# A change to a kernel

A Trainium2 kernel in raw Bass. Each change is traced through the code before it is run; then its result is given, and at the end why.

## The inputs

The reference program's inputs, by name, type and shape:

~~~text
x: float32 [6250, 128]
src: int32 [200000]
dst: int32 [200000]
edge_type_200: int32 [200000]
L0_gnn_emb_rel: float32 [200, 128]
L0_gnn_loop_weight: float32 [128, 128]
L0_gnn_attn_fc_w: float32 [128, 384]
L0_gnn_attn_fc2_w: float32 [1, 128]
L1_gnn_rel_embed: float32 [200, 128]
L1_gnn_W_r1: float32 [128, 128]
L1_gnn_W_sl1: float32 [128, 128]
L1_gnn_W_el1: float32 [128, 128]
L1_gnn_W_r2: float32 [128, 128]
L1_gnn_W_sl2: float32 [128, 128]
L1_gnn_W_el2: float32 [128, 128]
~~~

## The kernel

This version passes the check below. Parts that the changes do not touch are left out, as marked.

~~~python
from contextlib import ExitStack, contextmanager
import concourse.bass as bass
from concourse import mybir
F32 = mybir.dt.float32
BF16 = mybir.dt.bfloat16
I32 = mybir.dt.int32
I16 = mybir.dt.int16
ALU = mybir.AluOpType
ACT = mybir.ActivationFunctionType
AX = mybir.AxisListType.X
P = 128
N, D, R, E = 6250, 128, 200, 200000
R2 = R - P
# ... lines 14 to 20 stand in the diff
EP = 125
EW = E // EP
NS = EW // GRAN
HW = 132
CUTS = ((0, 112), (112, EP))
G = 5
KG = N // G
TG = TN // G
GC = 2
GW = GC * P // GRAN
GB = 128
NGB = -(-KG // GB)
KGP = NGB * GB
HI = NT
CW = G * HI
JB = 5
BT = TG // JB
BCH = JB * GC
HGR = 32
NHG = KGP // HGR
HNODES = HGR * G
XP = 25
NXP = NT // XP
# ... lines 44 to 55 stand in the diff
NBMAX = -(-E // WIN)
PADW = -(-(NBMAX * WIN) // P) - E // P + 1
PAD = P * PADW
NODST = 16383.0
GRP = 4
NG = -(-C // GRP)
# ... lines 62 to 67 stand in the diff
for k_ in range(QK):
    SEQ["dr", 0, k_] = len(SEQ)
for t_ in range(NT):
    if t_ + 1 < NT:
        for k_ in range(QK):
            SEQ["dr", t_ + 1, k_] = len(SEQ)
    if t_ == 0:
        for b_ in range(NGB):
            SEQ["idx", b_] = len(SEQ)
    for k_ in range(3 * BT):
# ... lines 78 to 82 left out
    def link(self, ins):
        ins.then_inc(self.sem, 1)
        self.count += 1
        self.eng.wait_ge(self.sem, self.base + self.count)
# ... lines 87 to 96 left out
def build(nc, x, src, dst, etype, emb_rel, loop_w, fc_w, fc2_w, rel_emb, W_r, W_sl, W_el, out):
    ctx = ExitStack()
    with ctx:
        def sb(name, shape, dt=F32):
            return ctx.enter_context(nc.sbuf_tensor(name, shape, dt))
        def sem(name):
            return ctx.enter_context(nc.semaphore(name))
        def dram(name, shape, dt):
            return nc.dram_tensor(name, shape, dt, kind="Internal").ap()
        d16, e16 = dram("dst16", (E,), I16), dram("etype16", (E,), I16)
# ... lines 107 to 117 stand in the diff
            at_[0] = word
        def carve(shape, dt=F32):
            n = 1
            for d_ in shape[1:]:
                n *= d_
            size = n
            n = n if dt in (F32, I32) else -(-n // 2)
            v_ = arena[:, at_[0]:at_[0] + n]
            at_[0] += n
            assert at_[0] <= AW, at_[0]
            if dt != F32:
                v_ = v_.bitcast(dt)[:, 0:size]
            names = "abcd"[:len(shape) - 1]
# ... lines 131 to 204 stand in the diff
        norm = sb("norm", [P, NT])
        iso = sb("iso", [P, NT])
        niso = sb("niso", [P, NT])
# ... lines 208 to 210 left out
        xt = sb("xt", [P, 3, D])
        nT = sb("nT", [P, 2, P])
        idx2 = sb("idx2", [P, 2, 2, TG * GC * 2], BF16)
# ... lines 214 to 234 left out
        Zd = sb("Zd", [P, 2, 4], BF16)
# ... lines 236 to 241 stand in the diff
        iotab = sb("iotab", [P, 256], BF16)
# ... lines 243 to 248 left out
        ident = sb("ident", [P, P])
        identb = sb("identb", [P, P], BF16)
        onesb = sb("onesb", [P, 1], BF16)
        ones = sb("ones", [P, P])
        epst = sb("epst", [P, 1])
        w2 = sb("w2", [P, 1])
        wall = sb("wall", [P, 2, ND3])
        wlp = sb("wlp", [P, D + 2])
        relW = sb("relW", [P, 2, 2, ND3], BF16)
# ... lines 258 to 265 left out
        agg2 = sb("agg2", [P, 2, D])
        endv = sb("endv", [1, 8])
        bank = [ctx.enter_context(nc.psum_tensor(f"bank{i}", [P, 512], F32)) for i in range(8)]
# ... lines 269 to 277 left out
        def s(name):
            if name not in S:
                S[name] = s(spare.pop()) if name.startswith("g_") else sem(name)
            return S[name]
        def seq(*key):
            return SEQ[key]
# ... lines 284 to 321 left out
        def sp_fast(sp):
            def load_lists(t):
                first = sp.value_load(plan_i[0:1, t:t + 1], min_val=0, max_val=E - WIN)
                if t >= 2:
                    sp.wait_ge(s("u_done"), t - 1)
                for a, w in ((src, srcw), (dst, dstw), (etype, etw)):
                    sp.dma_start(w[:, t % 2, :], a[bass.ds(first, WIN)].rearrange("(p c) -> p c", c=C)).then_inc(s("ld_w%d" % (t % 2)), 16)
                sp.dma_start(xt[0:TN, t % 3, :], x[t * TN:(t + 1) * TN]).then_inc(s("ld_xt%d" % (t % 3)), 16)
                return first
            def load_wide(t, first):
                if t >= 1:
                    sp.wait_ge(s("pb"), seq("dr", t - 1, QK - 1) + 1)
                for a, w in ((d16, dB), (e16, eB)):
                    sp.dma_start(w[:], a[bass.ds(first, WIN)].partition_broadcast(P)).then_inc(s("ld_wide"), 16)
            def reshape_terms(t):
                sp.wait_ge(s("ev"), seq("dr", t, QK - 1) + 1)
# ... lines 338 to 340 left out
                sp.wait_ge(s("dr_stored"), 16 * QB * (t + 1))
# ... lines 342 to 347 stand in the diff
            sp.wait_ge(s("st_l16"), 64)
# ... lines 349 to 353 left out
            for a, b in CUTS:
                sp.dma_start(rec[0:E // GRAN].rearrange("(p j) r -> p j r", p=EP)[a:b], recs[a:b]).then_inc(s("st_rec"), 16)
            for t in range(NT):
                if t + 2 < NT:
                    f2 = load_lists(t + 2)
# ... lines 359 to 383 stand in the diff
            pool.iota(thr_i[:], [[TN, NT + 1]], base=0, channel_multiplier=0).then_inc(s("iotas"), 1)
            pool.iota(kcol_i[:], [[CW * GB, NGB]], base=0, channel_multiplier=CW).then_inc(s("iotas"), 1)
            pool.iota(pcol_i[:], [[0, 1]], base=0, channel_multiplier=1).then_inc(s("iotas"), 1)
            pool.memset(ident[:], 0.0).then_inc(s("pool_c"), 1)
# ... lines 388 to 395 left out
            pool.tensor_scalar(d16s[0:EP], dall[0:EP], SHIFT, None, ALU.add).then_inc(s("d16_ready"), 1)
# ... lines 397 to 417 left out
        def act_shared(act):
# ... lines 419 to 425 left out
            for k in range(NXP):
                act.wait_ge(s("ld_x%d" % k), 32)
                act.activation(xs[0:EP, k * XP:(k + 1) * XP, 0:D], xin[0:EP, k * XP:(k + 1) * XP, :], ACT.Copy).then_inc(s("xs_copied"), 1)
        def act_evac(act, n, o, i):
            act.wait_ge(s("pb"), n + 1)
            act.activation(o, i, ACT.Copy).then_inc(s("ev"), 1)
        def act_fast(act):
            def terms(t):
                if t >= 1:
                    act.wait_ge(s("dr_stored"), 16 * QB * t)
                for k in range(QK):
                    n = seq("dr", t, k)
# ... lines 438 to 448 stand in the diff
                    d0 = (j * JB + 2 * i) * G
                    act_evac(act, n, AT[:, :, d0:d0 + w * G], bank[4 + n % NBK][:, 0:w * CW].rearrange("p (d h) -> p h d", h=HI))
# ... lines 451 to 456 stand in the diff
            terms(0)
            types(0)
            for t in range(NT):
# ... lines 460 to 464 left out
                for c in range(C):
                    n = t * C + c
                    if n >= RING:
                        act.wait_ge(s("acc_c"), n - RING + 1)
                    act.activation(hot[:, n % RING, :], hotb[:, c, :], ACT.Copy, scale=wexp[:, c:c + 1]).then_inc(s("wm"), 1)
# ... lines 470 to 512 stand in the diff
        def pe_shared(pe):
            pe.wait_ge(s("ld_att"), 16 * 5)
            pe.matmul(bank[0][:, 0:ND3], w2[:, 0:1].broadcast_to([P, P]), wfc[:], start=True, stop=True).then_inc(s("vb_ps"), 1)
            pe.matmul(bank[1][:, 0:1], wfc[:, D:2 * D], w2[:, 0:1], start=True, stop=True).then_inc(s("vd_ps"), 1)
# ... lines 517 to 522 left out
            pe.matmul(bank[2][0:NHG, 64:65], tri[0:NHG, 0:NHG], pf[0:NHG, HGR:HGR + 1], start=True, stop=True).then_inc(s("base_ps"), 1)
            pe.wait_ge(s("bad_ready"), 1)
            pe.matmul(bank[2][0:1, 128:130], ones[:, 0:1], vsum[:, 0:2], start=True, stop=True).then_inc(s("bad_ps"), 1)
        def pe_fast(pe):
# ... lines 527 to 540 left out
            def terms(t):
                pe.wait_ge(s("hotT_ready"), t + 1)
                for k in range(QK):
                    n = seq("dr", t, k)
                    b_ = before(n)
# ... lines 546 to 552 left out
            def types(t):
                pe.wait_ge(s("hot_ready"), t + 1)
                if t >= 1:
                    pe.wait_ge(s("cte"), 2 * t)
                for c in range(C):
                    pe.matmul(bank[3][:, 0:TN], toh[:, c, 0:P], hotb[:, c, 0:TN], start=(c == 0), stop=(c == C - 1))
                for c in range(C):
                    r = pe.matmul(bank[3][0:R2, TN:2 * TN], toh[:, c, P:R], hotb[:, c, 0:TN], start=(c == 0), stop=(c == C - 1))
# ... lines 561 to 571 stand in the diff
                for i in range(3):
                    n = seq("cnt", t, 3 * j + i)
                    b_ = before(n)
                    for gi in range(2 * i, min(2 * i + 2, JB)):
                        for c in range(GC):
# ... lines 577 to 582 stand in the diff
            self_out(0)
            pe.wait_ge(s("relT_c"), 1)
            for k in range(2):
                pe.matmul(bank[4 + k][:, 0:D], relT[:, 0:P], wall[:, k, 2 * D:ND3], start=True, stop=True)
                pe.matmul(bank[4 + k][0:R2, D:2 * D], relT[:, P:R], wall[:, k, 2 * D:ND3], start=True, stop=True).then_inc(s("relW_ps"), 1)
            pe.wait_ge(s("relW_used"), 1)
            terms(0)
# ... lines 590 to 596 stand in the diff
                pe.matmul(bank[0][0:1, 0:P], lf[:, C - 1:C], ident[:], start=True, stop=True)
                pe.matmul(bank[0][0:1, P:2 * P], lm_in[:, 0:1], ident[:], start=True, stop=True).then_inc(s("th_ps"), 1)
# ... lines 599 to 601 left out
                pe.matmul(bank[0][:, 2 * P:2 * P + 1], cfb[0:1, 0, :], ones[0:1, 0:1], start=True, stop=True)
# ... lines 603 to 608 stand in the diff
                    r = pe.matmul(bank[2][0:TN, 0:D + 2], hot[:, n % RING, 0:TN], rows[:, q, c, 0:D + 2], start=(c == 0), stop=(c == C - 1))
# ... lines 610 to 612 left out
                if t == 0:
                    types(1)
                    for b in range(NGB):
                        n = seq("idx", b)
                        pe.wait_ge(s("recc_ready"), b + 1)
                        b_ = before(n)
                        for m in range(2 * GC):
                            r = pe.transpose(b_[:, m * P:(m + 1) * P], recc[:, b % 2, m // GC, (m % GC) * P:(m % GC + 1) * P], ident[:])
# ... lines 621 to 679 stand in the diff
            v.memset(epst[:], EPS)
            v.memset(Kx[:], -BIG)
# ... lines 682 to 687 stand in the diff
            v.memset(xs[:, :, D + 1:D + 2], 1.0)
            v.memset(xs[:, :, D + 2:HW], 0.0)
# ... lines 690 to 763 left out
        def dve_fast(v, link):
# ... lines 765 to 785 left out
            def matches(out_, list_, two):
                shape = [P, WIN // 2, 2]
                return v.tensor_tensor(out_.rearrange("p (j t) -> p j t", t=2), list_.rearrange("p (j t) -> p j t", t=2),
# ... lines 789 to 795 stand in the diff
                v.tensor_tensor(rowl[0:1, 0:P - 1], rowd[0:1, 0, 1:P], rowd[0:1, 1, 0:P - 1], ALU.subtract)
# ... lines 797 to 826 left out
            def weights(t):
# ... lines 828 to 843 left out
                link(v.scalar_tensor_tensor(M[:], LS[:], cc[:, 1:2], M[:], ALU.add, ALU.max))
# ... lines 845 to 866 stand in the diff
                c0 = j * BCH * 2
                for kind, o in ((0, ohm), (1, ohl)):
                    r = paired(o[:, n % 2, :, :], idx2[:, t % 2, kind, c0:c0 + BCH * 2].rearrange("p (c t) -> p c t", t=2), BCH)
                r.then_inc(s("oh"), 1)
            def records():
# ... lines 872 to 884 left out
                v.scalar_tensor_tensor(recs[0:EP, :, 0:GRAN], dall[0:EP].rearrange("p (j r) -> p j r", r=GRAN), float(HI),
                                       a.rearrange("p (j r) -> p j r", r=GRAN), ALU.mult, ALU.add).then_inc(s("recs_ready"), 1)
# ... lines 887 to 890 left out
            terms(0)
# ... lines 892 to 897 stand in the diff
                    finalize(0)
                    prepare_edges(1)
                    for b in range(NGB):
                        v.wait_ge(s("ld_rec%d" % b), 16)
                        if b >= 2:
                            v.wait_ge(s("pb"), seq("idx", b - 2) + 1)
# ... lines 904 to 907 left out
                        r.then_inc(s("recc_ready"), 1)
# ... lines 909 to 991 stand in the diff
        here(0)
# ... lines 993 to 1202 left out
        def dve_general(v):
            gc = [0]
            def link(ins):
                ins.then_inc(s("g_seq"), 1)
                gc[0] += 1
                v.wait_ge(s("g_seq"), gc[0])
# ... lines 1209 to 1259 left out
            r1, r2 = g_small[:, 12:14], g_small[:, 14:16]
# ... lines 1261 to 1291 left out
            with v.Fori(0, NBMAX) as b:
# ... lines 1293 to 1308 left out
                with v.Fori(0, NT) as i:
                    one = bass.ds(i, 1)
                    mrun, bt = g_mrun[:, one], g_ssd[:, one, 1:2].rearrange("p a f -> p (a f)")
                    acc = g_acc[:, one, 0:D + 2].rearrange("p a f -> p (a f)")
# ... lines 1313 to 1381 left out
            for k in (1, 2):
# ... lines 1383 to 1411 left out
                with v.Fori(0, NT) as i:
# ... lines 1413 to 1421 left out
                    o0, o1, yt = tmp[0:TN, 0, :], tmp[0:TN, 1, :], g_acc[0:TN, one, 0:D].rearrange("p a f -> p (a f)")
# ... lines 1423 to 1443 left out
        def _(sp):
# ... lines 1445 to 1452 left out
        def _(pool):
# ... lines 1454 to 1461 left out
        def _(act):
# ... lines 1463 to 1470 left out
        def _(pe):
# ... lines 1472 to 1479 left out
        def _(v):
# ... lines 1481 to 1508 left out
~~~

## The check

Each version is built for the chip and then run in the instruction-level simulator with its race detector on. The run must end, and the outputs must be finite and agree with the reference within bounds. A version can fail by a data race, a semaphore race, a deadlock, NaN or inf, wrong values, a read of memory that it has not written, or a refusal by the build. The simulator fills memory that was never written with NaN and refuses most reads of bytes that still belong to an earlier tile.

## Change 1, to the kernel above

~~~diff
--- before.py
+++ after.py
@@ -14,7 +14,7 @@
 TN = 125
 NT = N // TN
 PAIRS = NT // 2
-C = 34
+C = 33
 HC = C // 2
 WIN = C * P
 GRAN = 32
@@ -44,12 +44,13 @@
 QB = 4
 QK = 4
 QW = WIN // (QB * QK)
-RING = 17
+RING = 12
 BIG = 1e30
 SHIFT = 128.0
 NBK = 2
-RD = 5
-HH = HI // 2
+RD = 4
+HS = HI + 2
+HH = HS // 2
 ND3 = 3 * D
 SLOPE = (1.0 / 8.0 + 1.0 / 3.0) / 2.0
 EPS = 1e-5
@@ -62,6 +63,17 @@
 TGRP = 8
 NTG = -(-C // TGRP)
 L0_LINKS = 37
+PIECES = []
+for t_ in range(NT - 1):
+    for h_ in range(t_ + 1, HI, HH):
+        PIECES.append((0, t_, h_, min(h_ + HH, HI)))
+LOWER = len(PIECES)
+for t_ in range(NT):
+    PIECES += [(1, t_, 0, HH), (1, t_, HH, HS)]
+PIECES_TO = []
+for m_, (k_, t_, h_, e_) in enumerate(PIECES):
+    if e_ == (HI if k_ == 0 else HS):
+        PIECES_TO.append(m_ + 1)
 assert EP * EW == E and NS * GRAN == EW and NT * TN == N and KG * G == N and TG * G == TN and BT * JB == TG
 assert QB * QK * QW == WIN and QW % C == 0 and CW <= 256 and NXP * XP == NT and NBMAX * WIN <= E + PAD
 SEQ = {}
@@ -107,11 +119,12 @@
         rec = dram("edge_records", (E // GRAN + 6, 2 * GRAN), F32)
         starts = dram("group_starts", (KGP + 8,), F32)
         drs = dram("edge_terms", (2, 3, WIN), F32)
-        counts = dram("counts", (NT, P, HI * TN), BF16)
+        counts = dram("counts", (NT, P, HS * TN), BF16)
+        x1d = dram("dense_input", (N, D), F32)
         rows0 = dram("rows0", (N, HW), F32)
         srcp, dstp, etp = (dram(n, (E + PAD,), I32) for n in ("src_padded", "dst_padded", "etype_padded"))
         table = [dram("rows_general", (N, HW), F32), dram("rows1", (N, D), F32), dram("rows2", (N, D), F32)]
-        AW = 46460
+        AW = 46464
         arena = sb("arena", [P, AW])
         at_ = [0]
         def here(word):
@@ -131,74 +144,86 @@
             if len(names) > 1:
                 v_ = v_.rearrange("p (%s) -> p %s" % (" ".join(names), " ".join(names)), **dict(zip(names[1:], shape[2:])))
             return v_
-        y = carve([P, NT, D])
-        CT = carve([P, 2, N], BF16)
-        L0_AT = at_[0]
+        hs0 = carve([P, NT, ND3], BF16)
+        acc = carve([P, NT, D])
+        ROWS_AT = at_[0]
         rows = carve([P, 2, C, HW])
         hot = carve([P, RING, P])
+        HOTB_AT = at_[0]
         hotb = carve([P, C, P], BF16)
         toh = carve([P, C, R], BF16)
+        LIST_AT = at_[0]
         dB = carve([P, WIN], I16)
         eB = carve([P, WIN], I16)
         tohT0 = carve([P, WIN], BF16)
         drow = carve([P, QK, QW])
-        REC_AT = at_[0]
+        AT_AT = at_[0]
         AT = carve([P, HI, TN], BF16)
+        OHM_AT = at_[0]
         ohm = carve([P, 2, BCH, CW], BF16)
         ohl = carve([P, 2, BCH, P], BF16)
-        idx = carve([P, 2 * GC, KGP], BF16)
+        ctb = carve([P, 2, 2, TN], BF16)
+        yr = carve([P, 2, D])
         hotT, tohT1 = dB.bitcast(BF16), eB.bitcast(BF16)
-        here(REC_AT)
-        recw = carve([P, NGB, GW, 2 * GRAN])
-        recc = carve([P, 2, 2, GW * GRAN])
-        assert at_[0] <= REC_AT + 3125 + 2500 + 1280
-        here(REC_AT)
+        here(0)
+        xs = carve([P, NT, HW])
         dall = carve([P, EW], I32)
-        srcl = carve([P, EW], I32)
-        ET_AT = at_[0]
-        etl = carve([P, EW], I32)
-        d16s = carve([P, EW], I16)
-        e16s = carve([P, EW], I16)
-        ohh = carve([P, NS, NHG], BF16)
-        olt = carve([P, NS, HGR + 2], BF16)
-        vb = carve([P, ND3])
+        wfc = carve([P, ND3])
+        embr = carve([P, 2, D])
+        relr = carve([P, 2, D])
+        relT = carve([P, R])
+        assert at_[0] <= 9600
+        here(9600)
         smp = carve([P, 4, NS])
         pf = carve([P, HGR + 2])
         tst = carve([P, 4, NT + 2])
         tri = carve([P, P])
         iota = carve([P, 256])
-        assert at_[0] <= REC_AT + 9465
-        here(ET_AT)
+        vb = carve([P, ND3])
+        IDX_AT = 16000 - 2 * KGP
+        SRC_AT = at_[0]
+        srcl = carve([P, EW], I32)
+        REC_AT = at_[0]
+        etl = carve([P, EW], I32)
+        d16s = carve([P, EW], I16)
+        e16s = carve([P, EW], I16)
+        assert at_[0] <= 16000
+        here(REC_AT)
         recs = carve([P, NS, 2 * GRAN])
-        assert at_[0] <= ET_AT + 3200
-        here(L0_AT)
-        xin = carve([P, NT, D])
-        here(L0_AT + 4488)
+        assert at_[0] <= REC_AT + 3200
+        here(IDX_AT)
+        idx = carve([P, KGP, 2 * GC], BF16)
+        here(1536)
         lo = carve([P, EW])
         q_i = lo.bitcast(I32)
         qf = carve([P, EW])
-        wfc = carve([P, ND3])
-        embr = carve([P, 2, D])
-        relr = carve([P, 2, D])
-        relT = carve([P, R])
-        assert at_[0] <= L0_AT + 8976
-        here(L0_AT + 8976)
         off = carve([P, EW])
-        here(L0_AT + 8976)
+        here(1536)
+        recw = carve([P, NGB, GW, 2 * GRAN])
+        recc = carve([P, 2, 2, GW * GRAN])
+        assert at_[0] <= 8200
+        here(ROWS_AT)
+        xin = carve([P, NT, D])
         prod = carve([P, XP, D])
-        here(L0_AT + 8976)
+        here(HOTB_AT)
+        viol = carve([P, EW])
+        here(AT_AT)
         iota_i = carve([P, 256], I32)
         thr_i = carve([P, NT + 1], I32)
         pcol_i = carve([P, 1], I32)
         kcol_i = carve([P, NGB], I32)
-        here(L0_AT + 8976 + 400)
-        viol = carve([P, EW])
-        here(0)
-        xs = carve([P, NT, HW])
-        here(L0_AT)
-        hs = [carve([P, NT, ND3], BF16) for _ in range(2)]
-        res = carve([P, NT, D])
+        here(OHM_AT)
+        ohh = carve([P, NS, NHG], BF16)
+        olt = carve([P, NS, HGR + 2], BF16)
+        here(ROWS_AT)
+        hs1 = carve([P, NT, ND3], BF16)
+        hs = [hs0, hs1]
+        here(HOTB_AT)
+        h1r = carve([P, 4, D])
+        yo = carve([P, 4, D])
+        here(LIST_AT)
         ring = carve([P, RD, HH, TN], BF16)
+        assert at_[0] <= AT_AT
         mv = sb("mv", [P, NT, 2])
         rstd = sb("rstd", [P, NT])
         degs = sb("degs", [P, NT])
@@ -236,6 +261,7 @@
         Zr = sb("Zr", [P, 2, 4], BF16)
         dpart = sb("dpart", [P, 4])
         fin = sb("fin", [P, 8])
+        nv = sb("nv", [P, 3, 2])
         stat = sb("stat", [P, 6])
         tmp = sb("tmp", [P, 2, D])
         slt = sb("slt", [P, 2, D])
@@ -342,6 +368,21 @@
                 if t >= 1:
                     sp.wait_ge(s("dr_summed"), t)
                 sp.dma_start(drw[:], drs[t % 2].rearrange("j (p c) -> p j c", c=C)).then_inc(s("ld_dr"), 16)
+            def store_counts(t):
+                sp.wait_ge(s("ev"), seq("cnt", t, 3 * BT - 1) + 1)
+                sp.dma_start(counts[t][:, 0:HI * TN], AT[:, :, :].rearrange("p h d -> p (h d)")).then_inc(s("at_stored"), 16)
+                sp.wait_ge(s("cte"), 2 * t + 2)
+                sp.dma_start(counts[t][:, HI * TN:HS * TN], ctb[:, t % 2, :, :].rearrange("p h d -> p (h d)")).then_inc(s("at_stored"), 16)
+            def store_x1(t):
+                sp.wait_ge(s("x1_ready"), t + 1)
+                sp.dma_start(x1d[t * TN:(t + 1) * TN], yr[0:TN, t % 2, :]).then_inc(s("x1_stored"), 16)
+            def load_piece(m):
+                k, t, h0, h1 = PIECES[m]
+                sp.wait_ge(s("at_stored"), 32 * (t + 1))
+                if m >= RD:
+                    sp.wait_ge(s("piece_done"), m - RD + 1)
+                sp.dma_start(ring[:, m % RD, 0:h1 - h0, :].rearrange("p h d -> p (h d)"), counts[t][:, h0 * TN:h1 * TN])\
+                    .then_inc(s("ring%d" % (m % RD)), 16)
             sp.wait_ge(s("pad_ready"), 1)
             sp.dma_start(rec[E // GRAN:E // GRAN + 6], agg2[0:6, 0, 0:2 * GRAN]).then_inc(s("st_rec"), 16)
             f0 = load_lists(0)
@@ -359,25 +400,33 @@
                     load_wide(t + 2, f2)
                 if t + 1 < NT:
                     reshape_terms(t + 1)
-                sp.wait_ge(s("ev"), seq("cnt", t, 3 * BT - 1) + 1)
-                sp.dma_start(counts[t], AT[:, :, :].rearrange("p h d -> p (h d)")).then_inc(s("at_stored"), 16)
-            sp.wait_ge(s("l0_done"), 1)
-            sp.wait_ge(s("at_stored"), 16 * NT)
-            for k in range(2):
-                for t in range(NT):
-                    n = k * NT + t
-                    for f in range(2):
-                        m = 2 * n + f
-                        if m >= RD:
-                            sp.wait_ge(s("half_done"), m - RD + 1)
-                        sp.dma_start(ring[:, m % RD, :, :].rearrange("p h d -> p (h d)"), counts[t][:, f * HH * TN:(f + 1) * HH * TN])\
-                            .then_inc(s("ring%d" % (m % RD)), 16)
-                    if k == 1 and t >= 2:
-                        sp.wait_ge(s("o_ready"), t - 1)
-                        sp.dma_start(out[(t - 2) * TN:(t - 1) * TN], y[0:TN, t - 2, :]).then_inc(s("out_stored"), 16)
+                else:
+                    for m in range(RD):
+                        load_piece(m)
+                store_x1(t)
+                store_counts(t)
+            def load_x1(t):
+                if t >= 3:
+                    sp.wait_ge(s("x1_used"), t - 2)
+                sp.dma_start(xt[0:TN, t % 3, :], x1d[t * TN:(t + 1) * TN]).then_inc(s("ld_x1%d" % (t % 3)), 16)
+            def store_out(t):
+                sp.wait_ge(s("o_ready"), t + 1)
+                sp.dma_start(out[t * TN:(t + 1) * TN], yo[0:TN, t % 4, :]).then_inc(s("out_stored"), 16)
+            for m in range(RD, LOWER):
+                load_piece(m)
+            sp.wait_ge(s("x1_stored"), 16 * NT)
+            for t in range(3):
+                load_x1(t)
+            for t in range(NT):
+                for m in (LOWER + 2 * t, LOWER + 2 * t + 1):
+                    if m >= RD:
+                        load_piece(m)
+                if t >= 2:
+                    store_out(t - 2)
+                    if t + 1 < NT:
+                        load_x1(t + 1)
             for t in (NT - 2, NT - 1):
-                sp.wait_ge(s("o_ready"), t + 1)
-                sp.dma_start(out[t * TN:(t + 1) * TN], y[0:TN, t, :]).then_inc(s("out_stored"), 16)
+                store_out(t)
             sp.wait_ge(s("out_stored"), 16 * NT)
         def pool_shared(pool):
             pool.iota(iota_i[:], [[1, 256]], base=0, channel_multiplier=0).then_inc(s("iotas"), 1)
@@ -438,11 +487,15 @@
                     act_evac(act, n, drow[0:99, k, :], bank[4 + n % NBK][0:99, 0:QW])
             def types(t):
                 act.wait_ge(s("ct_done"), t + 1)
-                act.activation(CT[:, 0, t * TN:(t + 1) * TN], bank[3][:, 0:TN], ACT.Copy).then_inc(s("cte"), 1)
-                act.activation(CT[0:R2, 1, t * TN:(t + 1) * TN], bank[3][0:R2, TN:2 * TN], ACT.Copy).then_inc(s("cte"), 1)
+                if t >= 2:
+                    act.wait_ge(s("at_stored"), 32 * (t - 1))
+                    act.wait_ge(s("pd0"), t - 1)
+                act.activation(ctb[:, t % 2, 0, :], bank[3][:, 0:TN], ACT.Copy).then_inc(s("cte"), 1)
+                act.activation(ctb[0:R2, t % 2, 1, :], bank[3][0:R2, TN:2 * TN], ACT.Copy).then_inc(s("cte"), 1)
             def batch(t, j):
                 if j == 0 and t >= 1:
-                    act.wait_ge(s("at_stored"), 16 * t)
+                    act.wait_ge(s("at_stored"), 32 * t)
+                    act.wait_ge(s("pd0"), t)
                 for i in range(3):
                     n = seq("cnt", t, 3 * j + i)
                     w = 2 if i < 2 else 1
@@ -451,6 +504,27 @@
             def self_in(t):
                 act.wait_ge(s("xT"), t + 1)
                 act.activation(nT[:, 0, 0:TN], bank[1][:, 0:TN], ACT.Copy).then_inc(s("xTc"), 1)
+            def roots(t):
+                act.wait_ge(s("var"), t + 1)
+                act.activation(nv[0:TN, 1, :], nv[0:TN, 0, :], ACT.Sqrt).then_inc(s("rs1"), 1)
+            def node_t(n):
+                act.wait_ge(s("hT"), n + 1)
+                if n < NT:
+                    act.activation(nT[:, 1, 0:TN], bank[6][:, ND3:ND3 + TN], ACT.Copy).then_inc(s("hTc"), 1)
+                else:
+                    act.activation(nT[:, n % 2, 0:TN], bank[n % 2][:, 0:TN], ACT.Copy).then_inc(s("hTc"), 1)
+            def node_a(k, t):
+                n = k * NT + t
+                b_ = bank[6] if k == 0 else bank[2 + n % 2]
+                act.wait_ge(s("nm"), n + 1)
+                act.activation(hs[k][0:TN, t, 0:D], b_[0:TN, 2 * D:ND3], ACT.Copy).then_inc(s("h0"), 1)
+                if n >= 2:
+                    act.wait_ge(s("res_set"), n - 1)
+                act.activation(slt[0:TN, n % 2, :], b_[0:TN, D:2 * D], ACT.Copy, scale=niso[0:TN, t:t + 1]).then_inc(s("h0"), 1)
+            def node_b(k, t):
+                n = k * NT + t
+                act.wait_ge(s("r1"), n + 1)
+                act.activation(hs[k][0:TN, t, D:2 * D], tmp[0:TN, n % 2, :], ACT.Copy).then_inc(s("h1"), 1)
             act.wait_ge(s("relT_ps"), 1)
             act.activation(relT[:], bank[2][:, 0:R], ACT.Copy).then_inc(s("relT_c"), 1)
             self_in(0)
@@ -470,43 +544,34 @@
                 if t + 1 < NT:
                     terms(t + 1)
                 if t == 0:
+                    roots(0)
                     types(1)
                     for b in range(NGB):
                         n = seq("idx", b)
-                        act_evac(act, n, idx[:, :, b * GB:(b + 1) * GB], bank[4 + n % NBK][:, :].rearrange("p (m g) -> p m g", g=GB))
+                        act_evac(act, n, idx[:, b * GB:(b + 1) * GB, :], bank[4 + n % NBK][:, :].rearrange("p (m g) -> p g m", g=GB))
                     for j in range(BT):
                         batch(0, j)
+                    node_t(0)
+                    node_a(0, 0)
+                    node_b(0, 0)
                 else:
                     for j in range(2):
                         batch(t, j)
+                    roots(t)
                     if t + 1 < NT:
                         types(t + 1)
-                    for j in range(2, BT):
-                        batch(t, j)
-            act.wait_ge(s("var"), 2)
-            act.activation(rstd[0:TN], mv[0:TN, :, 1], ACT.Sqrt, bias=epst[0:TN, 0:1]).then_inc(s("rs"), 1)
-            act.activation(norm[0:TN], degs[0:TN], ACT.Sqrt).then_inc(s("rs"), 1)
-            act.wait_ge(s("at_stored"), 16 * NT)
-            def node_t(n):
-                act.wait_ge(s("hT"), n + 1)
-                act.activation(nT[:, n % 2, 0:TN], bank[n % 2][:, 0:TN], ACT.Copy).then_inc(s("hTc"), 1)
-            def node_s(k, t):
-                n = k * NT + t
-                act.wait_ge(s("nm"), n + 1)
-                act.activation(hs[k][0:TN, t, 0:D], bank[2 + n % 2][0:TN, 2 * D:ND3], ACT.Copy).then_inc(s("h0"), 1)
-                if n >= 2:
-                    act.wait_ge(s("res_set"), n - 1)
-                act.activation(slt[0:TN, n % 2, :], bank[2 + n % 2][0:TN, D:2 * D], ACT.Copy, scale=niso[0:TN, t:t + 1]).then_inc(s("h0"), 1)
-                act.wait_ge(s("r1"), n + 1)
-                act.activation(hs[k][0:TN, t, D:2 * D], tmp[0:TN, n % 2, :], ACT.Copy).then_inc(s("h1"), 1)
+                    node_t(t)
+                    batch(t, 2)
+                    node_a(0, t)
+                    batch(t, 3)
+                    node_b(0, t)
+                    batch(t, 4)
+            node_t(NT)
             for t in range(NT):
-                node_t(t)
-                if t >= 1:
-                    node_s(0, t - 1)
-            node_s(0, NT - 1)
-            for t in range(NT):
-                node_t(NT + t)
-                node_s(1, t)
+                if t + 1 < NT:
+                    node_t(NT + t + 1)
+                node_a(1, t)
+                node_b(1, t)
             for t in range(NT):
                 act.wait_ge(s("var2"), t + 1)
                 act.activation(rstd[0:TN, t:t + 1], mv[0:TN, t, 1:2], ACT.Sqrt, bias=epst[0:TN, 0:1]).then_inc(s("rs2"), 1)
@@ -561,11 +626,9 @@
                 r.then_inc(s("ct_done"), 1)
             def degree(t):
                 pe.wait_ge(s("cte"), 2 * t + 2)
-                o = bank[3][0:TN, 2 * P + t:2 * P + t + 1]
-                pe.matmul(o, CT[:, 0, t * TN:(t + 1) * TN], onesb[:, 0:1], start=True, stop=False)
-                r = pe.matmul(o, CT[0:R2, 1, t * TN:(t + 1) * TN], onesb[0:R2, 0:1], start=False, stop=True)
-                if t == NT - 1:
-                    r.then_inc(s("deg_ps"), 1)
+                o = bank[2][0:TN, D + 2:D + 3]
+                pe.matmul(o, ctb[:, t % 2, 0, :], onesb[:, 0:1], start=True, stop=False)
+                pe.matmul(o, ctb[0:R2, t % 2, 1, :], onesb[0:R2, 0:1], start=False, stop=True)
             def batch(t, j):
                 pe.wait_ge(s("oh"), BT * t + j + 1)
                 sl = (BT * t + j) % 2
@@ -577,6 +640,23 @@
                             r = pe.matmul(b_[:, (gi - 2 * i) * CW:(gi - 2 * i + 1) * CW], ohl[:, sl, gi * GC + c, :], ohm[:, sl, gi * GC + c, :],
                                           start=(c == 0), stop=(c == GC - 1))
                     r.then_inc(s("pb"), 1)
+            def x1_in(t):
+                pe.wait_ge(s("x1_ready"), t + 1)
+                if t >= 1:
+                    pe.wait_ge(s("row_read"), t)
+                pe.transpose(bank[6][:, ND3:ND3 + TN], yr[0:TN, t % 2, :], ident[0:TN, 0:TN]).then_inc(s("hT"), 1)
+            def x1_node(t):
+                pe.wait_ge(s("hTc"), t + 1)
+                pe.matmul(bank[6][0:TN, 0:ND3], nT[:, 1, 0:TN], wall[:, 0, :], start=True, stop=True).then_inc(s("nm"), 1)
+            def row(t):
+                pe.wait_ge(s("ev"), seq("cnt", t, 3 * BT - 1) + 1)
+                pe.wait_ge(s("h0"), 2 * t + 2)
+                pe.wait_ge(s("hs_ready"), t + 1)
+                o = bank[6][0:TN, 0:ND3]
+                for h in range(t + 1):
+                    pe.matmul(o, AT[0:TN, h, :], hs0[0:TN, h, :], start=(h == 0), stop=False)
+                pe.matmul(o, ctb[:, t % 2, 0, :], relW[:, 0, 0, :], start=False, stop=False)
+                pe.matmul(o, ctb[0:R2, t % 2, 1, :], relW[0:R2, 0, 1, :], start=False, stop=True).then_inc(s("pd0"), 1)
             pe.transpose(bank[2][:, 0:P], relr[:, 0, :], ident[:])
             pe.transpose(bank[2][:, P:R], relr[0:R2, 1, :], ident[0:R2, 0:R2]).then_inc(s("relT_ps"), 1)
             self_in(0)
@@ -590,7 +670,6 @@
             types(0)
             for t in range(NT):
                 q = t % 2
-                degree(t)
                 if t + 1 < NT:
                     self_in(t + 1)
                 pe.wait_ge(s("th_ready"), t + 1)
@@ -603,6 +682,7 @@
                 pe.matmul(bank[0][:, 2 * P + 1:2 * P + 2], cfb[0:1, 1, :], ones[0:1, 0:1], start=True, stop=True).then_inc(s("cf_ps"), 1)
                 if t >= 1:
                     pe.wait_ge(s("fin"), t)
+                degree(t)
                 for c in range(C):
                     n = t * C + c
                     pe.wait_ge(s("wm"), n + 1)
@@ -621,59 +701,61 @@
                         r.then_inc(s("pb"), 1)
                     for j in range(BT):
                         batch(0, j)
+                    x1_in(0)
+                    x1_node(0)
                 else:
                     for j in range(2):
                         batch(t, j)
                     if t + 1 < NT:
                         types(t + 1)
-                    for j in range(2, BT):
+                    x1_in(t)
+                    batch(t, 2)
+                    x1_node(t)
+                    for j in range(3, BT):
                         batch(t, j)
-            def node_t(n, i):
-                pe.transpose(bank[n % 2][:, 0:TN], i, ident[0:TN, 0:TN]).then_inc(s("hT"), 1)
-            def node_m(k, t):
-                n = k * NT + t
+                row(t)
+            pe.wait_ge(s("ev"), len(SEQ))
+            pe.wait_ge(s("fin"), NT)
+            pe.wait_ge(s("self_used"), NT)
+            def node_t(t):
+                n = NT + t
+                pe.wait_ge(s("h_ready"), t + 1)
+                pe.transpose(bank[n % 2][:, 0:TN], h1r[0:TN, t % 4, :], ident[0:TN, 0:TN]).then_inc(s("hT"), 1)
+            def node_m(t):
+                n = NT + t
                 pe.wait_ge(s("hTc"), n + 1)
-                if n >= 2:
+                if t >= 2:
                     pe.wait_ge(s("r1"), n - 1)
                     pe.wait_ge(s("h0"), 2 * (n - 1))
-                pe.matmul(bank[2 + n % 2][0:TN, 0:ND3], nT[:, n % 2, 0:TN], wall[:, k, :], start=True, stop=True).then_inc(s("nm"), 1)
-            def product(k, t, between=None):
-                n = k * NT + t
-                if n >= 2:
-                    pe.wait_ge(s("sum_read"), n - 1)
-                o = bank[4 + n % 2][0:TN, 0:ND3]
-                for h in range(HI):
-                    m = 2 * n + h // HH
-                    if h % HH == 0:
-                        pe.wait_ge(s("ring%d" % (m % RD)), 16 * (m // RD + 1))
-                    if t == 0:
-                        pe.wait_ge(s("hs_ready"), k * NT + h + 1)
-                    if between is not None:
-                        between(h)
-                    r = pe.matmul(o, ring[0:TN, m % RD, h % HH, :], hs[k][0:TN, h, :], start=(h == 0), stop=False)
-                    if h % HH == HH - 1:
-                        r.then_inc(s("half_done"), 1)
-                pe.matmul(o, CT[:, 0, t * TN:(t + 1) * TN], relW[:, k, 0, :], start=False, stop=False)
-                pe.matmul(o, CT[0:R2, 1, t * TN:(t + 1) * TN], relW[0:R2, k, 1, :], start=False, stop=True).then_inc(s("pd"), 1)
-            for t in range(NT):
-                pe.wait_ge(s("x1_ready"), t + 1)
-                node_t(t, y[0:TN, t, :])
-                if t >= 1:
-                    node_m(0, t - 1)
-            node_m(0, NT - 1)
-            for t in range(NT):
-                def between(h):
-                    if t >= 1 and h == 16:
-                        pe.wait_ge(s("h_ready"), t)
-                        node_t(NT + t - 1, agg2[0:TN, (t - 1) % 2, :])
-                    if t >= 1 and h == 24:
-                        node_m(1, t - 1)
-                product(0, t, between)
-            pe.wait_ge(s("h_ready"), NT)
-            node_t(2 * NT - 1, agg2[0:TN, (NT - 1) % 2, :])
-            node_m(1, NT - 1)
-            for t in range(NT):
-                product(1, t)
+                pe.matmul(bank[2 + n % 2][0:TN, 0:ND3], nT[:, n % 2, 0:TN], wall[:, 1, :], start=True, stop=True).then_inc(s("nm"), 1)
+            AMID = {2: (node_t, NT - 3), 3: (node_m, NT - 4), 6: (node_t, NT - 2), 7: (node_m, NT - 3),
+                    10: (node_t, NT - 1), 11: (node_m, NT - 2), 15: (node_m, NT - 1)}
+            for m, (k, t, h0, h1) in enumerate(PIECES):
+                job = t if k == 0 else NT - 1 + t
+                first = t + 1 if k == 0 else 0
+                last = HI if k == 0 else HS
+                o = bank[4 + job % 2][0:TN, 0:ND3]
+                if h0 == first and job >= 2:
+                    pe.wait_ge(s("sum_read"), job - 1)
+                pe.wait_ge(s("ring%d" % (m % RD)), 16 * (m // RD + 1))
+                for h in range(h0, h1):
+                    if k == 1 and t == 0:
+                        if h in AMID:
+                            step, tile = AMID[h]
+                            step(tile)
+                        if h < HI:
+                            pe.wait_ge(s("hs_ready"), NT + h + 1)
+                    if h < HI:
+                        r = pe.matmul(o, ring[0:TN, m % RD, h - h0, :], hs[k][0:TN, h, :], start=(h == first), stop=(h == last - 1))
+                    else:
+                        n_ = P if h == HI else R2
+                        r = pe.matmul(o, ring[0:n_, m % RD, h - h0, :], relW[0:n_, k, h - HI, :], start=False, stop=(h == last - 1))
+                r.then_inc(s("piece_done"), 1)
+                if h1 == last:
+                    if k == 0 and t >= 2:
+                        node_t(t - 2)
+                    if k == 0 and t >= 3:
+                        node_m(t - 3)
         def dve_shared(v, link):
             v.memset(ones[:], 1.0).then_inc(s("consts"), 1)
             v.memset(onesb[:], 1.0)
@@ -682,6 +764,7 @@
             v.memset(cfb[:], -BIG)
             v.memset(full[:], -BIG)
             v.memset(vsum[:], 0.0)
+            v.memset(ctb[:], 0.0)
             v.memset(endv[:], float(E // GRAN))
             v.memset(agg2[:], -1000.0).then_inc(s("pad_ready"), 1)
             v.memset(viol[96:EP, EW - 1:EW], 0.0)
@@ -789,7 +872,10 @@
                                        two[:, None, :].broadcast_to(shape), ALU.is_equal)
             def prepare_wide(t):
                 v.wait_ge(s("self_ps"), t + 1)
-                v.tensor_tensor(y[0:TN, t, :], xt[0:TN, t % 3, :], bank[1][0:TN, P:P + D], ALU.add)
+                if t >= 2:
+                    v.wait_ge(s("hT"), t - 1)
+                    v.wait_ge(s("x1_stored"), 16 * (t - 1))
+                v.tensor_tensor(yr[0:TN, t % 2, :], xt[0:TN, t % 3, :], bank[1][0:TN, P:P + D], ALU.add)
                 split(bank[1][0:TN, P + D:P + D + 1], Zd[0:TN, t % 2, 0:3], TN).then_inc(s("self_used"), 1)
                 v.wait_ge(s("ld_wide"), 32 * (t + 1))
                 link(v.tensor_scalar(rowd[:], dB[0:1, :].rearrange("a (p c) -> a c p", c=C)[:, 0:C:C - 1, :], -BIG, None, ALU.mult))
@@ -845,22 +931,53 @@
                 link(v.scalar_tensor_tensor(M[:], M[:], 0.01, M[:], ALU.mult, ALU.max))
                 v.tensor_tensor(z[:, 0:C], le[:], M[:], ALU.subtract).then_inc(s("z_ready"), 1)
             def finalize(t):
-                a = bank[2]
+                a, yt = bank[2], yr[0:TN, t % 2, :]
                 v.wait_ge(s("acc_c"), C * (t + 1))
-                v.tensor_scalar(fin[0:TN, 1:2], a[0:TN, D + 1:D + 2], 0.5, None, ALU.is_lt)
+                v.tensor_scalar(iso[0:TN, t:t + 1], a[0:TN, D + 1:D + 2], 0.5, None, ALU.is_lt)
+                v.tensor_scalar(niso[0:TN, t:t + 1], a[0:TN, D + 1:D + 2], 0.5, None, ALU.is_ge)
+                v.tensor_scalar(nv[0:TN, 0, 1:2], a[0:TN, D + 2:D + 3], 1.0, None, ALU.max)
                 link(v.tensor_scalar(fin[0:TN, 0:1], a[0:TN, D + 1:D + 2], 0.5, None, ALU.max))
                 link(v.reciprocal(fin[0:TN, 2:3], fin[0:TN, 0:1]))
-                v.scalar_tensor_tensor(y[0:TN, t, :], a[0:TN, 0:D], fin[0:TN, 2:3], y[0:TN, t, :], ALU.mult, ALU.add).then_inc(s("fin"), 1)
+                v.scalar_tensor_tensor(yt, a[0:TN, 0:D], fin[0:TN, 2:3], yt, ALU.mult, ALU.add).then_inc(s("fin"), 1)
                 v.wait_ge(s("fin"), t + 1)
-                link(v.scalar_tensor_tensor(y[0:TN, t, :], xt[0:TN, t % 3, :], fin[0:TN, 1:2], y[0:TN, t, :], ALU.mult, ALU.add))
-                link(v.bn_stats(stat[0:TN, :], y[0:TN, t, :]))
-                v.bn_aggr(mv[0:TN, t, :], stat[0:TN, :])
+                link(v.scalar_tensor_tensor(yt, xt[0:TN, t % 3, :], iso[0:TN, t:t + 1], yt, ALU.mult, ALU.add))
+                link(v.bn_stats(stat[0:TN, :], yt))
+                link(v.bn_aggr(mv[0:TN, t, :], stat[0:TN, :]))
+                v.tensor_scalar(nv[0:TN, 0, 0:1], mv[0:TN, t, 1:2], EPS, None, ALU.add).then_inc(s("var"), 1)
+            def normalise(t):
+                yt = yr[0:TN, t % 2, :]
+                v.wait_ge(s("rs1"), t + 1)
+                v.reciprocal(norm[0:TN, t:t + 1], nv[0:TN, 1, 1:2])
+                link(v.reciprocal(nv[0:TN, 2, 0:1], nv[0:TN, 1, 0:1]))
+                v.tensor_scalar(yt, yt, mv[0:TN, t, 0:1], nv[0:TN, 2, 0:1], ALU.subtract, ALU.mult).then_inc(s("x1_ready"), 1)
+            def node_in(k, t):
+                n = k * NT + t
+                b_ = bank[6] if k == 0 else bank[2 + n % 2]
+                v.wait_ge(s("nm"), n + 1)
+                v.wait_ge(s("h0"), 2 * n + 2)
+                v.scalar_tensor_tensor(acc[0:TN, t, :], b_[0:TN, 0:D], iso[0:TN, t:t + 1], slt[0:TN, n % 2, :], ALU.mult, ALU.add)\
+                    .then_inc(s("res_set"), 1)
+                if n >= 2:
+                    v.wait_ge(s("hs_ready"), n - 1)
+                v.tensor_tensor(tmp[0:TN, n % 2, :], b_[0:TN, 2 * D:ND3], hs[k][0:TN, t, 0:D], ALU.subtract).then_inc(s("r1"), 1)
+            def node_out(k, t):
+                n = k * NT + t
+                v.wait_ge(s("h1"), n + 1)
+                v.tensor_tensor(hs[k][0:TN, t, 2 * D:ND3], tmp[0:TN, n % 2, :], hs[k][0:TN, t, D:2 * D], ALU.subtract)\
+                    .then_inc(s("hs_ready"), 1)
+            def row_sum(t):
+                v.wait_ge(s("pd0"), t + 1)
+                v.wait_ge(s("res_set"), t + 1)
+                a, n_ = acc[0:TN, t, :], norm[0:TN, t:t + 1]
+                link(v.scalar_tensor_tensor(a, bank[6][0:TN, 0:D], n_, a, ALU.mult, ALU.add))
+                link(v.scalar_tensor_tensor(a, bank[6][0:TN, D:2 * D], n_, a, ALU.mult, ALU.add))
+                v.scalar_tensor_tensor(a, bank[6][0:TN, 2 * D:ND3], n_, a, ALU.mult, ALU.add).then_inc(s("row_read"), 1)
             def batch(t, j):
                 n = BT * t + j
                 if j == 0:
                     for kind in range(2):
-                        r = v.tensor_copy(idx2[:, t % 2, kind, :].rearrange("p (g c t) -> p c g t", c=GC, t=2),
-                                          idx[:, kind * GC:(kind + 1) * GC, t * TG:(t + 1) * TG][:, :, :, None].broadcast_to([P, GC, TG, 2]))
+                        r = v.tensor_copy(idx2[:, t % 2, kind, :].rearrange("p (g c t) -> p g c t", c=GC, t=2),
+                                          idx[:, t * TG:(t + 1) * TG, kind * GC:(kind + 1) * GC][:, :, :, None].broadcast_to([P, TG, GC, 2]))
                     link(r)
                 if n >= 2:
                     v.wait_ge(s("pb"), seq("cnt", (n - 2) // BT, 3 * ((n - 2) % BT) + 2) + 1)
@@ -892,6 +1009,8 @@
             for t in range(NT):
                 more = t + 1 < NT
                 weights(t)
+                if t >= 1:
+                    row_sum(t - 1)
                 if more:
                     prepare_wide(t + 1)
                 if t == 0:
@@ -909,83 +1028,64 @@
                     v.wait_ge(s("ev"), seq("idx", NGB - 1) + 1)
                     for j in range(BT):
                         batch(0, j)
+                    normalise(0)
+                    node_in(0, 0)
                 else:
                     for j in range(2):
                         batch(t, j)
                     finalize(t)
                     if more:
                         prepare_edges(t + 1)
-                    for j in range(2, BT):
+                    normalise(t)
+                    for j in range(2, 4):
                         batch(t, j)
+                    node_in(0, t)
+                    batch(t, 4)
+                node_out(0, t)
                 if more:
                     terms(t + 1)
-            v.wait_ge(s("deg_ps"), 1)
-            deg = bank[3][0:TN, 2 * P:2 * P + NT]
-            v.tensor_scalar(iso[0:TN], deg, 0.0, None, ALU.is_equal)
-            v.tensor_scalar(niso[0:TN], deg, 0.0, None, ALU.is_gt)
-            v.tensor_scalar(degs[0:TN], deg, 1.0, None, ALU.max).then_inc(s("var"), 2)
-            v.wait_ge(s("rs"), 2)
-            v.nop().then_inc(s("l0_done"), 1)
-            v.reciprocal(norm[0:TN], norm[0:TN])
-            link(v.reciprocal(rstd[0:TN], rstd[0:TN]))
-            v.wait_ge(s("at_stored"), 16 * NT)
-            def node_in(k, t):
-                n = k * NT + t
-                b_ = bank[2 + n % 2]
-                v.wait_ge(s("nm"), n + 1)
-                v.wait_ge(s("h0"), 2 * n + 2)
-                v.scalar_tensor_tensor(res[0:TN, t, :], b_[0:TN, 0:D], iso[0:TN, t:t + 1], slt[0:TN, n % 2, :], ALU.mult, ALU.add)\
-                    .then_inc(s("res_set"), 1)
-                if n >= 2:
-                    v.wait_ge(s("hs_ready"), n - 1)
-                v.tensor_tensor(tmp[0:TN, n % 2, :], b_[0:TN, 2 * D:ND3], hs[k][0:TN, t, 0:D], ALU.subtract).then_inc(s("r1"), 1)
-            def node_out(k, t):
-                n = k * NT + t
-                v.wait_ge(s("h1"), n + 1)
-                v.tensor_tensor(hs[k][0:TN, t, 2 * D:ND3], tmp[0:TN, n % 2, :], hs[k][0:TN, t, D:2 * D], ALU.subtract)\
-                    .then_inc(s("hs_ready"), 1)
-            for t in range(NT):
-                v.tensor_scalar(y[0:TN, t, :], y[0:TN, t, :], mv[0:TN, t, 0:1], rstd[0:TN, t:t + 1], ALU.subtract, ALU.mult)\
-                    .then_inc(s("x1_ready"), 1)
-                if t >= 2:
-                    node_in(0, t - 2)
+            row_sum(NT - 1)
+            v.wait_ge(s("row_read"), NT)
+            def layer_sum(job, t, o):
+                b_, n_ = bank[4 + job % 2], norm[0:TN, t:t + 1]
+                v.wait_ge(s("piece_done"), PIECES_TO[job])
+                link(v.scalar_tensor_tensor(o, b_[0:TN, 0:D], n_, acc[0:TN, t, :], ALU.mult, ALU.add))
+                link(v.scalar_tensor_tensor(o, b_[0:TN, D:2 * D], n_, o, ALU.mult, ALU.add))
+                v.scalar_tensor_tensor(o, b_[0:TN, 2 * D:ND3], n_, o, ALU.mult, ALU.add).then_inc(s("sum_read"), 1)
+                v.wait_ge(s("sum_read"), job + 1)
+            for t in range(NT + 3):
+                if t < NT:
+                    o = h1r[0:TN, t % 4, :]
+                    if t >= 4:
+                        v.wait_ge(s("hT"), NT + t - 3)
+                    if t < NT - 1:
+                        layer_sum(t, t, o)
+                        v.scalar_tensor_tensor(o, o, SLOPE, o, ALU.mult, ALU.max).then_inc(s("h_ready"), 1)
+                    else:
+                        v.scalar_tensor_tensor(o, acc[0:TN, t, :], SLOPE, acc[0:TN, t, :], ALU.mult, ALU.max).then_inc(s("h_ready"), 1)
+                        v.wait_ge(s("h_ready"), NT)
                 if t >= 3:
-                    node_out(0, t - 3)
-            node_in(0, NT - 2)
-            node_out(0, NT - 3)
-            node_in(0, NT - 1)
-            node_out(0, NT - 2)
-            node_out(0, NT - 1)
-            def gather_sum(k, t):
-                n = k * NT + t
-                o = agg2[0:TN, t % 2, :]
-                v.wait_ge(s("pd"), n + 1)
-                b_ = bank[4 + n % 2]
-                if k == 0 and t >= 2:
-                    v.wait_ge(s("hTc"), NT + t - 1)
-                link(v.scalar_tensor_tensor(o, b_[0:TN, 0:D], norm[0:TN, t:t + 1], res[0:TN, t, :], ALU.mult, ALU.add))
-                link(v.scalar_tensor_tensor(o, b_[0:TN, D:2 * D], norm[0:TN, t:t + 1], o, ALU.mult, ALU.add))
-                v.scalar_tensor_tensor(o, b_[0:TN, 2 * D:ND3], norm[0:TN, t:t + 1], o, ALU.mult, ALU.add).then_inc(s("sum_read"), 1)
-                v.wait_ge(s("sum_read"), n + 1)
-                return v.scalar_tensor_tensor(o, o, SLOPE, o, ALU.mult, ALU.max)
-            for t in range(NT):
-                if t >= 1:
-                    node_in(1, t - 1)
-                    node_out(1, t - 1)
-                gather_sum(0, t).then_inc(s("h_ready"), 1)
-            node_in(1, NT - 1)
-            node_out(1, NT - 1)
+                    node_in(1, t - 3)
+                    node_out(1, t - 3)
             def normalised(t):
+                yt = yo[0:TN, t % 4, :]
                 v.wait_ge(s("rs2"), t + 1)
                 link(v.reciprocal(rstd[0:TN, t:t + 1], rstd[0:TN, t:t + 1]))
-                v.tensor_scalar(y[0:TN, t, :], y[0:TN, t, :], mv[0:TN, t, 0:1], rstd[0:TN, t:t + 1], ALU.subtract, ALU.mult)\
-                    .then_inc(s("o_ready"), 1)
-            v.wait_ge(s("h_ready"), NT)
+                v.tensor_scalar(yt, yt, mv[0:TN, t, 0:1], rstd[0:TN, t:t + 1], ALU.subtract, ALU.mult).then_inc(s("o_ready"), 1)
             for t in range(NT):
-                link(gather_sum(1, t))
-                link(v.tensor_tensor(y[0:TN, t, :], y[0:TN, t, :], agg2[0:TN, t % 2, :], ALU.add))
-                link(v.bn_stats(stat[0:TN, :], y[0:TN, t, :]))
-                v.bn_aggr(mv[0:TN, t, :], stat[0:TN, :]).then_inc(s("var2"), 1)
+                o, yt = h1r[0:TN, t % 4, :], yo[0:TN, t % 4, :]
+                if t == 0:
+                    v.wait_ge(s("hT"), 2 * NT)
+                layer_sum(NT - 1 + t, t, o)
+                link(v.scalar_tensor_tensor(o, o, SLOPE, o, ALU.mult, ALU.max))
+                v.wait_ge(s("ld_x1%d" % (t % 3)), 16 * (t // 3 + 1))
+                if t >= 4:
+                    v.wait_ge(s("out_stored"), 16 * (t - 3))
+                v.tensor_tensor(yt, xt[0:TN, t % 3, :], o, ALU.add).then_inc(s("x1_used"), 1)
+                v.wait_ge(s("x1_used"), t + 1)
+                link(v.bn_stats(stat[0:TN, :], yt))
+                link(v.bn_aggr(mv[0:TN, t, :], stat[0:TN, :]))
+                v.nop().then_inc(s("var2"), 1)
                 if t >= 1:
                     normalised(t - 1)
             normalised(NT - 1)
~~~

### Trace

1. The hunks, in order.
   - Constants: C 33, RING 12, RD 4, HS 52, HH 26, and the PIECES tables.
   - DRAM: `counts` widened, `x1d` added. AW becomes 46464 and the arena is re-carved. `nv` is added.
   - SP: `store_counts`, `store_x1`, `load_piece`, `load_x1`, `store_out`.
   - ACT: `ctb` replaces CT; `roots`, `node_t`, `node_a`, `node_b` are interleaved with the tiles.
   - PE: `degree` moves to bank 2, `x1_in`/`x1_node`/`row` use bank 6, and a piece loop is added.
   - DVE: `yr` replaces y; `normalise`, `row_sum`, `layer_sum` and the last loop with `yo` are added.

2. Constants. WIN = 4224, QW = 264 = 8*33, NBMAX = 48, and 48*4224 = 202752 against E+PAD = 202944, so the asserts hold. PIECES for k=0 gives two pieces for t=0..22 and one for t=23..48, so LOWER = 72. PIECES_TO has 49+50 = 99 entries and the largest job is 98. Consistent.

3. Arena words. hs0 ends at 9600, acc 16000, rows 24712, hot 26248, hotb 28360, toh 31660, dB 33772, eB 35884, tohT0 37996, drow 39052, AT 42177, ohm 44677, ohl 45957, ctb 46207, yr 46463. That is below AW 46464. The ring takes 4*1625 = 6500 words from 31660, ending at 38160, below 39052. Space outside the arena grows by about 24 bytes. It fits.

4. Does acc overwrite idx before it is read? idx is 13440..16000, with 50 words per tile. acc[48] ends at 15872 and idx for tile 49 begins at 15890. acc[49] is written after batch(49,0) has copied its indices. Closed, by 18 words.

5. `lo`, `qf`, `off` and `recw` now lie over xs (0..6600). The wait on the rows0 store is in lines left out (872-884, 887-890). Old y[0] also lay over xs, so some wait had to precede its write; its place relative to `records()` is not shown. Left open with low weight.

6. ctb. `types(t)` waits `at_stored` 32*(t-1) and `pd0` t-1, so both stores and row(t-2) are past. `v.memset(ctb[:], 0.0)` fills partitions 72..127 of the second half, which the store reads. Each tile adds two DMAs of 16. Store t-1 is not yet issued at that wait, because its AT evacuation comes later on ACT. The count is therefore full. Closed.

7. yr. `prepare_wide(t)` waits `hT` t-1 and `x1_stored` 16*(t-1). For t=2 these are 1 and 16, with only store 0 issued. x1_ready for tile t-1 comes later on DVE, so no later store can supply the count. Closed.

8. Bank 2. `degree(t)` starts column 130 after `fin` >= t. It finishes its group before the aggregation starts columns 0..129. The Trainium skill on PSUM says the first flag clears bits, not data, so column 130 survives until finalize reads it. Closed.

9. Bank 6. x1_in(t) waits row_read t. ACT copies; x1_node waits hTc; DVE node_in waits h0 2t+2; row(t) waits hs_ready t+1, which follows DVE's reads; row_sum waits pd0. PE, ACT and DVE take turns. No collision is visible.

10. Does a middle tile deadlock? At t=20 PE runs batches 0 and 1, types(21), x1_in, batch 2, x1_node, batches 3 and 4, row. ACT runs batches 0 and 1, roots, types, node_t, batch 2, node_a, batch 3, node_b, batch 4. DVE runs batches 0 and 1, finalize, prepare_edges(21), normalise, batches 2 and 3, node_in, batch 4, node_out. Each wait has its producer earlier in this order. It runs.

11. Ring loading at t=49. SP had waited for `ev` of dr 49 and for `dr_stored` in reshape_terms(49). The readers of hotT, tohT and drow are finished. Each slot has its own semaphore `"ring%d"`, and a reload waits `piece_done` m-3. Closed.

12. Layer 0 remainder. Job t ends with node_t(t-2) and node_m(t-3). After job 48, node_t has reached 46 and node_m 45. AMID supplies 47, 48, 49 and 46..49. DVE at t=49 takes node_in(1,46), whose nm comes at h=3; the last comes at h=15, before hs_ready 100 is needed at h=49. The h1r slots wait `hT` NT+t-3, that is node_t(t-4). Closed.

13. Last loop inputs. load_x1 uses `"ld_x1%d" % (t % 3)`, one semaphore per slot, and waits `x1_used` t-2. A slot never has two loads in flight. SP's order (pieces t, store t-2, load t+1) has no cycle with DVE's normalised(t-1).

14. yo reuse. The slot is t%4 and DVE does `v.wait_ge(s("out_stored"), 16 * (t - 3))` for t >= 4. All output stores add 16 to the single `out_stored`. At t=4 the wait is 16, meant for store 0. By then normalised(1) (DVE trip 2) and normalised(2) (trip 3) have given o_ready 2 and 3, so SP may have issued stores 1 and 2.

15. Does anything make store 1 wait for store 0 to complete? SP's store_out waits only `o_ready`; between stores it waits `at_stored`, `piece_done` and `x1_used`. DVE's first wait on out_stored is at t=4 itself. Nothing does. The Trainium skill on DMA states that completion is not FIFO per issuing engine and that two DMAs in flight on one semaphore can let a count pass before the earlier one has landed. Hence increments from stores 1 or 2 can meet the value 16 in place of store 0's.

16. A middle trip, t=20: the wait is 272, meant for stores 0..16. Stores 17 and 18 may be issued. The earlier wait at t=19 covers 256, so store 16 is unproven when 17's increments count. The same holds through t=49. The final SP wait 16*50 is full and sound.

17. The other new counters (`at_stored`, `x1_stored`, ring, ld_x1) are full counts or per slot. `out_stored` alone is waited on at a partial count with later stores possibly in flight. Values would probably be right in a timed run, since stores are well spaced. The forecast is a semaphore race on `out_stored`, ahead of the unseen xs ordering of step 5. A pass would need the detector to order stores of one queue.

Verdict before the run: it fails with a semaphore race (chance of passing: 38 in 100).

### Result

The version failed with a semaphore race.

~~~text
SemaphoreRace: DVE (I-42507) waits for semaphore $144 out_stored >= 16, which can be met by SP (I-2083) (incremented it to 16) and also by SP (I-2103) (incremented it to 48): on hardware the wait may pass after either.
~~~

## Trying a fix

Steps 14 and 15 found this: DVE's `out_stored` >= 16 is the t = 4 wait, SP I-2083 is store 0 and I-2103, at 48, is store 2. A repair must order each store's increment after the previous store's; `store_out` can do so without another semaphore.

~~~diff
--- before.py
+++ after.py
@@ -411,4 +411,6 @@
                 sp.dma_start(xt[0:TN, t % 3, :], x1d[t * TN:(t + 1) * TN]).then_inc(s("ld_x1%d" % (t % 3)), 16)
             def store_out(t):
+                if t >= 1:
+                    sp.wait_ge(s("out_stored"), 16 * t)
                 sp.wait_ge(s("o_ready"), t + 1)
                 sp.dma_start(out[t * TN:(t + 1) * TN], yo[0:TN, t % 4, :]).then_inc(s("out_stored"), 16)
~~~

Before store t is issued, exactly t stores have been, so SP's wait for 16 * t is a full count. Later increments therefore follow those that any DVE wait counts, which closes every trip. An earlier store finishes on its own, so no cycle appears, and no semaphore or space is added. What remains is a fault hidden behind this stop, such as wrong values late in the last loop. Chance of passing: 79 in 100.

The patched version passed the check.

The pass confirms that no wait on `out_stored` is ambiguous any longer, and shows no second fault; the patched version was not run on a chip. The patch cures the race but adds more order than slot reuse needs: SP waits for store t - 1 before issuing store t, though neighbouring stores use different `yo` slots, so output stores no longer overlap. A semaphore per slot, as `"ld_x1%d"` has, would keep that overlap. So the sentence before the patch is too strict where it says that a repair must order each store's increment after the previous store's.

## Why change 1 failed

The rule is that of the wait for at least a count: an uncounted increment is safe if it is ordered after the wait, or after the increments that the wait counted. Before the change there was nothing to protect: each tile of `y` had its own space, and the only wait on these stores was SP's total, `16 * NT`.

On a chip too the count can be met early (not run). By the Trainium skill's DMA page, an HWDGE DMA on k engines posts 16 − k at once. If k is 5 for 125 rows, two stores post 22 before any data lands, so the count alone does not show that `yo` has been read.

The trace in hindsight. The trace's forecast was right. Steps 14 to 16 decided it; their values 16, 272 and 256, and the three stores possibly issued by t = 4, recount correctly.

Step 17 is false where it says "`out_stored` alone is waited on at a partial count with later stores possibly in flight". `load_piece(4)` waits for `at_stored` at 96 after the stores of tile 49 are issued. It is safe because ACT's `act.wait_ge(s("at_stored"), 32 * t)` at t = 49 already proves 1568 before those stores. For the same reason the step's first sentence is false where it counts `at_stored` among the counters that are full counts or per slot.

Step 5 rested on left-out lines. The patched version's pass leaves no fault there that this check sees.

To carry over. When a change turns one-buffer-per-tile output into a ring of slots, check each partial-count wait on a shared DMA semaphore: list the later stores that may already be issued, and see whether the increment of each is ordered after those that the wait counts, for instance because another wait proves these complete before the later store is issued.
